# A change to a kernel

A Trainium2 kernel in raw Bass. Each change is traced through the code before it is run; then its result is given, and at the end why.

## The inputs

From the reference program:

~~~python
kernel_name = 'mk_xattn_ffn_d4_seqx_r8_3d7530'
~~~

The reference program's inputs, by name, type and shape:

~~~text
x: float32 [64, 64, 128]
ctx_1024: float32 [64, 64, 128]
L0_xattn_Wq: float32 [128, 128]
L0_xattn_bq: float32 [128]
L0_xattn_Wk: float32 [128, 128]
L0_xattn_bk: float32 [128]
L0_xattn_Wv: float32 [128, 128]
L0_xattn_bv: float32 [128]
L0_xattn_Wo: float32 [128, 128]
L0_xattn_bo: float32 [128]
L0_ffn_router_w: float32 [8, 128]
L0_ffn_expert_w1: float32 [8, 512, 128]
L0_ffn_expert_b1: float32 [8, 512]
L0_ffn_expert_w2: float32 [8, 128, 512]
L0_ffn_expert_b2: float32 [8, 128]
L1_xattn_Wq: float32 [128, 128]
L1_xattn_bq: float32 [128]
L1_xattn_Wk: float32 [128, 128]
L1_xattn_bk: float32 [128]
L1_xattn_Wv: float32 [128, 128]
L1_xattn_bv: float32 [128]
L1_xattn_Wo: float32 [128, 128]
L1_xattn_bo: float32 [128]
L1_ffn_router_w: float32 [16, 128]
L1_ffn_router_b: float32 [16]
L1_ffn_w1: float32 [16, 128, 512]
L1_ffn_b1: float32 [16, 512]
L1_ffn_w2: float32 [16, 512, 128]
L1_ffn_b2: float32 [16, 128]
L2_xattn_igate_w: float32 [8, 384]
L2_xattn_igate_b: float32 [8]
L2_xattn_fgate_w: float32 [8, 384]
L2_xattn_fgate_b: float32 [8]
L2_xattn_out_w: float32 [128]
L2_ffn_Wr: float32 [8, 128]
L2_ffn_W1: float32 [8, 128, 512]
L2_ffn_b1: float32 [8, 512]
L2_ffn_W2: float32 [8, 512, 128]
L2_ffn_b2: float32 [8, 128]
L2_ffn_fw1: float32 [128, 512]
L2_ffn_fb1: float32 [512]
L2_ffn_fw2: float32 [512, 128]
L2_ffn_fb2: float32 [128]
L3_xattn_Wq: float32 [128, 128]
L3_xattn_bq: float32 [128]
L3_xattn_Wk: float32 [128, 128]
L3_xattn_bk: float32 [128]
L3_xattn_Wv: float32 [128, 128]
L3_xattn_bv: float32 [128]
L3_xattn_Wo: float32 [128, 128]
L3_xattn_bo: float32 [128]
L3_ffn_w1: float32 [512, 128]
L3_ffn_conv_w: float32 [512, 1, 3]
L3_ffn_conv_b: float32 [512]
L3_ffn_w2: float32 [128, 512]
~~~

## The kernel

This version passes the check below. Parts that the changes do not touch are left out, as marked.

~~~python
import numpy as np
from contextlib import ExitStack
import concourse.bass as bass
from concourse import mybir
FP32 = mybir.dt.float32
BF16 = mybir.dt.bfloat16
I32 = mybir.dt.int32
U32 = mybir.dt.uint32
ALU = mybir.AluOpType
ACT = mybir.ActivationFunctionType
AX = mybir.AxisListType
B, S, C = 64, 64, 128
TOK = B * S
P = 128
TILES = TOK // P
GT = 4
GROUP = GT * P
NG = TILES // GT
PAIRS = GT
# ... lines 20 to 25 left out
class Chain:
    def __init__(self, engine, sem, per=0):
        self.engine, self.sem, self.per, self.base, self.n = engine, sem, per, 0, 0
# ... lines 29 to 34 left out
    def sync(self):
        self.engine.wait_ge(self.sem, self.base + self.n)
# ... lines 37 to 39 left out
class Kit:
    def __init__(self, nc, A, ctx):
        self.nc, self.A = nc, A
        sb = lambda name, shape, dt=FP32: ctx.enter_context(nc.sbuf_tensor(name, shape, dt))
        self.X = sb("residual", [P, TILES, C])
# ... lines 45 to 50 left out
        self.minus_half = sb("minus_half", [P, GT])
# ... lines 52 to 57 left out
    def passed(self, engine):
        engine.sem_inc(self.marks, 1)
def scoped(nc, stack, tag):
    sb = lambda name, shape, dt=FP32: stack.enter_context(nc.sbuf_tensor(f"{tag}_{name}", shape, dt))
    ps = lambda name, shape, dt=FP32: stack.enter_context(nc.psum_tensor(f"{tag}_{name}", shape, dt))
# ... lines 63 to 73 left out
def layernorm(nc, v, chain, x_group, xn, stats, mv, var, var_ready, rstd, rstd_ready, turn, passed):
# ... lines 75 to 77 left out
    passed(v)
# ... lines 79 to 81 left out
    nc.vector.tensor_scalar(var[:, :], mv[:, :, 1], LN_EPS, None, ALU.add).then_inc(var_ready, 1)
    v.wait_ge(rstd_ready, turn + 1)
    for j in range(GT):
        ins = nc.vector.tensor_scalar(xn[:, j, :], x_group(j), mv[:, j, 0:1], rstd[:, j:j + 1], ALU.subtract, ALU.mult)
    return ins
def inverse_root(nc, pool, var, var_ready, rstd, rstd_ready, minus_half, turn):
    pool.wait_ge(var_ready, turn + 1)
    nc.gpsimd.tensor_tensor(rstd[:, :], var[:, :], minus_half[:, :], ALU.pow).then_inc(rstd_ready, 1)
def load_x(kit):
    nc, A = kit.nc, kit.A
    with ExitStack() as st:
# ... lines 93 to 96 left out
        def _(v):
            nc.vector.memset(kit.minus_half[:, :], -0.5)
        @block.sync
        def _(sp):
            sp.dma_start(kit.X[:, :, :], A["x"].rearrange("(t p) c -> p t c", p=P)).then_inc(loaded, 16)
# ... lines 102 to 106 left out
def store_x(kit, out):
    nc = kit.nc
    with ExitStack() as st:
# ... lines 110 to 113 left out
        def _(sp):
            sp.dma_start(out.rearrange("(t p) c -> p t c", p=P), kit.X[:, :, :]).then_inc(stored, 16)
            sp.wait_ge(stored, 16)
def pipelined(engine, steps, count, step, loop_from, loop_to):
    assert (loop_to - loop_from) % 2 == 0
    def plain(a, b):
        for n in range(a, b):
            step(n, n % 2, lambda i: 0 <= i < count, lambda i, k: i >= k)
    plain(steps[0], loop_from)
    with engine.Fori(0, (loop_to - loop_from) // 2) as m:
        for u in range(2):
            step(m * 2 + (loop_from + u), (loop_from + u) % 2, lambda i: True, lambda i, k: True)
    plain(loop_to, steps[1])
def mha(kit, tag, experts=None):
    nc = kit.nc
    H, DH = 16, C // 16
    HH = H // 2
    VW = 2 * 2 * DH + 2
    with ExitStack() as st:
        sb, _, _ = scoped(nc, st, tag)
        QT, KT = sb("QT", [C, TOK]), sb("KT", [C, TOK])
        V2 = sb("V2", [P, TILES, 2 * HH // 2, VW])
        mha_project(kit, tag, experts, QT, KT, V2, DH, VW)
        mha_attend(kit, tag, QT, KT, V2, H, DH, HH, VW)
def mha_project(kit, tag, experts, QT, KT, V2, DH, VW):
    nc, A = kit.nc, kit.A
    NB = GROUP // S
    with ExitStack() as st:
# ... lines 142 to 146 left out
        cT = [sb(f"cT{i}", [C, NB, 2, S]) for i in range(2)]
        stats, mv, var, rstd = sb("stats", [P, GT, 6]), sb("mv", [P, GT, 2]), sb("var", [P, GT]), sb("rstd", [P, GT])
# ... lines 149 to 153 left out
        var_ready, rstd_ready, xn_ready, xT_ps, xnT_ready, q_ps, k_ps, v_ps, qT_ready, kT_ready, v_ready, dve, ones_set, bo_added = (
            sem(n) for n in "var_ready rstd_ready xn_ready xT_ps xnT_ready q_ps k_ps v_ps qT_ready kT_ready v_ready dve ones_set bo_added".split())
        X = kit.X
        results = Results(kit, experts, sb, sem) if experts else None
        block = st.enter_context(nc.Block())
        span = (-1, NG + 1)
        def run(engine, step):
            pipelined(engine, span, NG, step, 2, NG - 2)
        @block.sync
        def _(sp):
            for n in ("Wk", "Wv"):
                sp.dma_start(w[n][:, :], A[f"{tag}_{n}"]).then_inc(wkv_in, 16)
            def step(n, s, live, after):
                if live(n + 1):
                    if after(n + 1, 2):
                        sp.wait_ge(v_ps, 2 * n)
                    for twice in range(2):
                        sp.dma_start(cT[1 - s][:, :, twice, :], A["ctxT"][:, bass.ds((n + 1) * GROUP, GROUP)].rearrange(
                            "c (b s) -> c b s", s=S)).then_inc(ctx_in[1 - s], 16)
            run(sp, step)
        @block.gpsimd
        def _(pool):
            pool.wait_ge(rest_in, 16 * 5)
            if results:
                results.fetch(pool, 0, 0, lambda i, k: i >= k)
            def step(n, s, live, after):
# ... lines 180 to 188 stand in the diff
        def _(act):
            act.dma_start(half_mask[:, :], A["half_mask8"]).then_inc(rest_in, 16)
            for n in bias:
                act.dma_start(bias[n][:, :], A[f"{tag}_{n}"].rearrange("(c a) -> c a", a=1)).then_inc(rest_in, 16)
            act.dma_start(w["Wq"][:, :], A[f"{tag}_Wq"]).then_inc(rest_in, 16)
            act.dma_start(bo[:, :], A[f"{tag}_bo"].rearrange("(a c) -> a c", a=1).to_broadcast([P, C])).then_inc(rest_in, 16)
            act.wait_ge(rest_in, 16 * 5)
            def step(n, s, live, after):
                if live(n + 1):
                    act.wait_ge(k_ps, n + 2)
                    nc.scalar.activation(KT[:, bass.ds((n + 1) * GROUP, GROUP)], p_k[:, :], ACT.Identity, bias=bias["bk"][:, :]).then_inc(kT_ready, 1)
                if live(n - 1):
                    act.wait_ge(q_ps, n)
                    nc.scalar.activation(QT[:, bass.ds((n - 1) * GROUP, GROUP)], p_q[:, :], ACT.Identity, bias=bias["bq"][:, :]).then_inc(qT_ready, 1)
# ... lines 203 to 207 left out
        def _(v):
# ... lines 209 to 214 left out
            def values(g):
                for half in range(2):
                    v.wait_ge(v_ps, 2 * g + half + 1)
                    for b in range(4):
                        vin = p_v[half][:, C * b:C * b + C].rearrange("p (f i c) -> p i f c", f=2, c=2 * DH)
                        vout = V2[:, bass.ds(g * GT + 2 * half + b // 2, 1), 4 * (b % 2):4 * (b % 2) + 4, 0:4 * DH].squeeze(1)
# ... lines 221 to 224 left out
            def step(n, s, live, after):
                x = lambda j: X[:, bass.ds(n * GT + j, 1), :].squeeze(1)
                if live(n):
# ... lines 228 to 233 left out
                    kit.passed(v)
# ... lines 235 to 238 left out
                    nc.vector.tensor_scalar(var[:, :], mv[:, :, 1], LN_EPS, None, ALU.add).then_inc(var_ready, 1)
                if live(n + 1):
                    values(n + 1)
                if live(n):
                    v.wait_ge(rstd_ready, n + 1)
                    if after(n, 2):
                        v.wait_ge(xT_ps, n - 1)
                    for j in range(GT):
                        ins = nc.vector.tensor_scalar(xn[s][:, j, :], x(j), mv[:, j, 0:1], rstd[:, j:j + 1], ALU.subtract, ALU.mult)
                    ins.then_inc(xn_ready, 1)
            run(v, step)
        @block.tensor
        def _(pe):
            pe.wait_ge(wkv_in, 32)
            def step(n, s, live, after):
# ... lines 254 to 272 left out
                if live(n):
                    pe.wait_ge(xn_ready, n + 1)
# ... lines 275 to 280 left out
def mha_attend(kit, tag, QT, KT, V2, H, DH, HH, VW):
    nc, A = kit.nc, kit.A
    SCALE = DH ** -0.5
    with ExitStack() as st:
        sb, ps, sem = scoped(nc, st, tag + "_a")
        Wo, bv = sb("Wo", [C, C]), sb("bv", [C, 1])
        head_mask, fold = sb("head_mask", [P, HH]), sb("fold", [P, S])
        Qz = [sb(f"Qz{i}", [C, 2, 2, S]) for i in range(2)]
        Km = [sb(f"Km{i}", [C, 2, HH, S]) for i in range(2)]
# ... lines 290 to 300 left out
        X = kit.X
        block = st.enter_context(nc.Block())
        pair = lambda j: bass.ds(j * P, P)
        def run(engine, step):
            pipelined(engine, (-3, TILES + 3), TILES, step, 6, TILES - 4)
# ... lines 306 to 312 left out
        def _(pool):
            pool.wait_ge(consts_in, 64)
            def keys(j, s, after):
# ... lines 316 to 318 left out
                for b in range(2):
                    ins = nc.gpsimd.tensor_tensor(Km[s][:, b], kt[:, b].unsqueeze(1).to_broadcast([P, HH, S]),
                                                  head_mask[:, :].unsqueeze(2).to_broadcast([P, HH, S]), ALU.mult)
# ... lines 322 to 354 left out
        def _(v):
# ... lines 356 to 359 left out
            def subtract_max(j, s, after):
                v.wait_ge(s_ps, j + 1)
                s3 = p_s[s][:, :].rearrange("p (h k) -> p h k", k=S)
                nc.vector.tensor_reduce(mx[:, s, :], s3, AX.X, ALU.max).then_inc(mx_ready, 1)
# ... lines 364 to 368 left out
            def normalise(j, s, after):
# ... lines 370 to 376 left out
                for f in range(2):
                    q = slice(f * S, (f + 1) * S)
                    ins = nc.vector.tensor_tensor(
                        O[s][q, :, f, :].rearrange("p b (i a c) -> p b i a c", a=2, c=DH),
                        po[q, :, f * 2 * DH:(f + 1) * 2 * DH].rearrange("p (b i) (a c) -> p b i a c", b=2, c=DH),
                        r[q].rearrange("p (b i a) -> p b i a", b=2, a=2).unsqueeze(4).to_broadcast([S, 2, HH // 2, 2, DH]),
                        ALU.mult)
                ins.then_inc(o_ready, 1)
            def step(n, s, live, after):
                if live(n + 1):
                    subtract_max(n + 1, 1 - s, after)
                if live(n - 3):
                    v.wait_ge(y_ps, n - 2)
                    x = X[:, bass.ds(n - 3, 1), :].squeeze(1)
# ... lines 391 to 395 left out
        def _(pe):
            pe.wait_ge(consts_in, 64)
            pe.wait_ge(zeros_set, 4)
            def step(n, s, live, after):
# ... lines 400 to 411 left out
                if live(n - 1):
# ... lines 413 to 415 left out
                    for h in range(2):
                        pe.wait_ge(pT_ready, 2 * j + h + 1)
                        for i in range(4 * h, 4 * h + 4):
                            ins = nc.tensor.matmul(p_o[:, i * VW:(i + 1) * VW], PT[:, i * P:(i + 1) * P],
                                                   V2[:, bass.ds(j, 1), i, :].squeeze(1), start=True, stop=True)
# ... lines 421 to 439 left out
class Moe:
    def __init__(self, routed, cap, fallback, gates):
# ... lines 442 to 444 left out
        self.tiles = most + most % 2
# ... lines 446 to 457 left out
def moe(kit, tag):
    nc = kit.nc
    with ExitStack() as st:
        sb, _, _ = scoped(nc, st, tag)
        E = MOES[tag].experts
        kit.W1, kit.W2 = sb("w1", [C, E, FF]), sb("w2", [P, E, FK, C])
        kit.B1, kit.B2 = sb("b1", [P, E, FK]), sb("b2", [P, E, C])
# ... lines 465 to 469 left out
        r.tile_expert = sb("tile_expert", [1, MOES[tag].tiles], I32)
# ... lines 471 to 476 left out
def router(kit, tag, r):
    nc, A, m = kit.nc, kit.A, MOES[tag]
    E = m.routed
    with ExitStack() as st:
# ... lines 481 to 483 left out
        stats, mv, var, rstd = sb("stats", [P, GT, 6]), sb("mv", [P, GT, 2]), sb("var", [P, GT]), sb("rstd", [P, GT])
# ... lines 485 to 488 left out
        weights, var_ready, rstd_ready, xn_ready = sem("weights"), sem("var_ready"), sem("rstd_ready"), sem("xn_ready")
        xT_ps, xnT_ready, logits_ps, lg_read, topped, kept, dve = (
            sem(n) for n in ("xT_ps", "xnT_ready", "logits_ps", "lg_read", "topped", "kept", "dve"))
        N_WEIGHTS = 32
        X = kit.X
        block = st.enter_context(nc.Block())
        def run(engine, step):
            pipelined(engine, (0, NG + 1), NG, step, 2, NG)
# ... lines 497 to 502 left out
        def _(pool):
            def step(n, s, live, after):
                if live(n):
                    inverse_root(nc, pool, var, var_ready, rstd, rstd_ready, kit.minus_half, n)
            run(pool, step)
        @block.tensor
        def _(pe):
            pe.wait_ge(weights, N_WEIGHTS)
            def step(n, s, live, after):
# ... lines 512 to 519 left out
                if live(n):
                    pe.wait_ge(xn_ready, n + 1)
# ... lines 522 to 528 left out
        def _(act):
            def step(n, s, live, after):
                if live(n):
# ... lines 532 to 535 left out
                    act.wait_ge(xn_ready, n + 1)
                    nc.scalar.activation(kit.XN[:, bass.ds(n * GT, GT), :], xn[s][:, :, :], ACT.Copy).then_inc(kept, 1)
            run(act, step)
        @block.vector
        def _(v):
            v.wait_ge(weights, N_WEIGHTS)
            LN = 2
            def step(n, s, live, after):
                x = lambda j: X[:, bass.ds(n * GT + j, 1), :].squeeze(1)
                if live(n):
# ... lines 546 to 554 left out
                    nc.vector.tensor_scalar(var[:, :], mv[:, :, 1], LN_EPS, None, ALU.add).then_inc(var_ready, 1)
# ... lines 556 to 561 left out
                if live(n):
                    v.wait_ge(rstd_ready, n + 1)
# ... lines 564 to 568 left out
                    ins.then_inc(xn_ready, 1)
                if live(n - 1):
# ... lines 571 to 582 left out
                    tiles = bass.ds(m * GT, GT)
                    nc.vector.tensor_copy(r.values[:, tiles, :], top[:, :, 0:TOP_K])
                    nc.vector.tensor_copy(r.logits[:, tiles, :], lg[:, :, :])
                    nc.vector.tensor_copy(r.chosen[:, tiles, :], top_i[:, :, 0:TOP_K]).then_inc(topped, 1)
            run(v, step)
def plan(kit, tag, r):
    nc, A, m = kit.nc, kit.A, MOES[tag]
    E, R, T = m.experts, m.routed, TILES
    with ExitStack() as st:
# ... lines 592 to 621 left out
        def _(v):
# ... lines 623 to 684 left out
            n = m.tiles
            c.step(tt(le[:, :, :], cum[0:1, :].unsqueeze(1).to_broadcast([1, n, E]), iota[0:1, 0:n].unsqueeze(2).to_broadcast([1, n, E]), ALU.is_le))
            c.step(nc.vector.tensor_reduce(te[:, :], le[:, :, :], AX.X, ALU.add))
            c.done(ts(r.tile_expert[:, :], te[:, :], float(E - 1), None, ALU.min))
            for k in range(TOP_K):
                c.step(nc.vector.tensor_reduce(kp[:, k, :], M[k][:, :, :].rearrange("p e t -> p t e"), AX.X, ALU.add))
                c.step(tt(pos[:, :, :], M[k][:, :, :], row[:, :, :], ALU.mult))
                c.step(nc.vector.tensor_reduce(sl[:, k, :], pos[:, :, :].rearrange("p e t -> p t e"), AX.X, ALU.add))
# ... lines 693 to 704 left out
            else:
                c.step(nc.vector.tensor_reduce(es[:, :], ex[:, :, :], AX.X, ALU.add))
# ... lines 707 to 722 left out
def dispatch(kit, tag, r):
    nc = kit.nc
    with ExitStack() as st:
# ... lines 726 to 731 left out
        def _(v):
            with v.Fori(0, NG) as g:
                for j in range(GT):
                    v.wait_ge(sent[j], 32 * g)
                    nc.vector.tensor_copy(rows[:, j, :], kit.XN[:, bass.ds(g * GT + j, 1), :].squeeze(1))
                    nc.vector.tensor_copy(where[:, j, :], r.slot_out[:, bass.ds(g * GT + j, 1), :].squeeze(1)).then_inc(staged[j], 1)
        @block.gpsimd
        def _(pool):
            with pool.Fori(0, NG) as g:
                for j in range(GT):
                    pool.wait_ge(staged[j], g + 1)
                    kit.passed(pool)
# ... lines 744 to 747 left out
            for j in range(GT):
                pool.wait_ge(sent[j], 32 * NG)
def run_experts(kit, tag, r):
    nc, m = kit.nc, MOES[tag]
    T = m.tiles
    HALF = FF // 2
    with ExitStack() as st:
# ... lines 755 to 765 left out
        def expert(engine, i):
            return engine.value_load(r.tile_expert[0:1, bass.ds(i, 1)], min_val=0, max_val=m.experts - 1)
        def steps(engine, body):
            body(0, 0, 0, True)
            body(1, 1, 0, True)
            with engine.Fori(0, (T - 2) // 2) as n:
# ... lines 772 to 774 left out
        def _(sp):
            def load(i, s, half, first):
                if not first:
                    sp.wait_ge(x_ps, i - 1)
                sp.dma_start(xin[:, s, :], kit.packed[bass.ds(i * P, P), :]).then_inc(in_done[s], 16)
            steps(sp, load)
        @block.gpsimd
        def _(pool):
            pool.wait_ge(*experts)
            def weights(i, s, half, first):
# ... lines 785 to 787 left out
                nc.gpsimd.tensor_copy(w1[s][:, HALF:], kit.W1[:, bass.ds(e, 1), HALF:].squeeze(1)).then_inc(w1b_ready, 1)
                if not first:
                    pool.wait_ge(hb_ready, i - 1)
                nc.gpsimd.tensor_copy(b1[:, s, :], kit.B1[:, bass.ds(e, 1), :].squeeze(1)).then_inc(b1_ready, 1)
            steps(pool, weights)
        @block.scalar
        def _(act):
            act.wait_ge(*experts)
            def weights(i, s, half, first):
# ... lines 797 to 799 left out
                nc.scalar.activation(w1[s][:, :HALF], kit.W1[:, bass.ds(e, 1), :HALF].squeeze(1), ACT.Copy).then_inc(w1a_ready, 1)
# ... lines 801 to 804 left out
            def send(i, s, half):
                act.wait_ge(y_ready, i + 1)
                act.dma_start(kit.expert_out[bass.ds(i * P, P), :], y[:, s, :]).then_inc(out_done[s], 16)
# ... lines 808 to 827 left out
        def _(v):
# ... lines 829 to 840 left out
            def add_b2(i, s, half, first=False):
# ... lines 842 to 845 left out
                nc.vector.tensor_tensor(y[:, s, :], p_y[s][:, 0:C], kit.B2[:, bass.ds(e, 1), :].squeeze(1), ALU.add).then_inc(y_ready, 1)
# ... lines 847 to 865 left out
        def _(pe):
# ... lines 867 to 880 left out
            def down(i, s, first=False):
# ... lines 882 to 885 left out
                for k in range(FK):
                    ins = nc.tensor.matmul(p_y[s][:, 0:C], hT[s][:, k, :], kit.W2[:, bass.ds(e, 1), k, :].squeeze(1),
# ... lines 888 to 907 left out
class Results:
    def __init__(self, kit, tag, sb, sem):
        self.kit, self.nc, self.rows_there = kit, kit.nc, MOES[tag].tiles * P
# ... lines 911 to 914 left out
    def stage(self, g, s):
        self.nc.vector.tensor_copy(self.where[s][:, :, :], self.kit.slot_back[:, bass.ds(g * GT, GT), :]).then_inc(self.staged, 1)
    def add(self, v, g, s, live):
        nc, X = self.nc, self.kit.X
        if live(g + 1):
            self.stage(g + 1, 1 - s)
        for k in range(TOP_K):
            for j in range(GT):
                if k == 0:
                    v.wait_ge(self.here[s][j], 16 * (g - s) + 32)
                t = bass.ds(g * GT + j, 1)
                x = X[:, t, :].squeeze(1)
                ins = nc.vector.scalar_tensor_tensor(x, self.rows[s][:, j, k, :], self.kit.gate[:, k, t], x, ALU.mult, ALU.add)
            if k == 0:
                ins.then_inc(self.halved, 1)
# ... lines 930 to 935 stand in the diff
            pool.wait_ge(self.added, g - 1)
        self.kit.passed(pool)
        for j in range(GT):
            for k in range(TOP_K):
                self.nc.gpsimd.indirect_dma_start(
                    out=self.rows[s][:, j, k, :], out_offset=None, in_=self.kit.expert_out[0:self.rows_there, :],
                    in_offset=bass.IndirectOffsetOnAxis(ap=self.where[s][:, j, k:k + 1], axis=0)).then_inc(self.here[s][j], 16)
def attention(kit, tag, experts):
    nc, A = kit.nc, kit.A
    SCALE = C ** -0.5
    NB = GROUP // S
    with ExitStack() as st:
# ... lines 948 to 952 left out
        stats, mv, var, rstd = sb("stats", [P, GT, 6]), sb("mv", [P, GT, 2]), sb("var", [P, GT]), sb("rstd", [P, GT])
        xn = [sb(f"xn{i}", [P, GT, C]) for i in range(2)]
        xnT = sb("xnT", [C, TOK])
        QT, KT, V = ([sb(f"{n}{i}", shape) for i in range(2)] for n, shape in (("QT", [C, GROUP]), ("KT", [C, GROUP]), ("V", [S, NB * C])))
        Pm, mx, su, rs = sb("Pm", [P, PAIRS, S]), sb("mx", [P, PAIRS]), sb("su", [P, PAIRS]), sb("rs", [P, PAIRS])
# ... lines 958 to 960 left out
        kv_in, rest_in, dve, var_ready, rstd_ready = (sem(n) for n in ("kv_in", "rest_in", "dve", "var_ready", "rstd_ready"))
        ctx_in = [sem(f"ctx_in{i}") for i in range(2)]
        (xn_ready, xT_ps, xnT_ready, q_ps, k_ps, v_ps, qT_ready, kT_ready, v_ready, s_ps, mx_ready, d_ready, e_ready, sums, p_ready, t_ps,
         pT_ready, a_ps, a_ready, y_ps, y_added, bo_added) = (sem(n) for n in (
             "xn_ready xT_ps xnT_ready q_ps k_ps v_ps qT_ready kT_ready v_ready s_ps mx_ready d_ready e_ready sums p_ready t_ps "
             "pT_ready a_ps a_ready y_ps y_added bo_added").split())
        X = kit.X
        results = Results(kit, experts, sb, sem)
        block = st.enter_context(nc.Block())
        group, tiles = lambda n: bass.ds(n * GROUP, GROUP), lambda n: bass.ds(n * GT, GT)
        def run(engine, step):
            pipelined(engine, (-2, NG + 2), NG, step, 3, NG - 3)
# ... lines 973 to 987 left out
        @block.gpsimd
        def _(pool):
            pool.wait_ge(rest_in, 96)
            results.fetch(pool, 0, 0, lambda i, k: i >= k)
            def step(n, s, live, after):
# ... lines 993 to 1001 stand in the diff
        def _(act):
            act.wait_ge(rest_in, 96)
            def step(n, s, live, after):
                t = 1 - s
                if live(n - 1):
# ... lines 1007 to 1026 left out
        def _(v):
# ... lines 1028 to 1030 left out
            def step(n, s, live, after):
                x = lambda j: X[:, bass.ds((n + 2) * GT + j, 1), :].squeeze(1)
                wide = lambda t: t[:, :].unsqueeze(2).to_broadcast([P, PAIRS, S])
                if live(n - 1):
                    v.wait_ge(s_ps, n)
                    s3 = p_st[:, 0:PAIRS * S].rearrange("p (j k) -> p j k", k=S)
                    nc.vector.tensor_reduce(mx[:, :], s3, AX.X, ALU.max).then_inc(mx_ready, 1)
# ... lines 1038 to 1041 left out
                if live(n + 2):
# ... lines 1043 to 1047 left out
                    kit.passed(v)
# ... lines 1049 to 1052 left out
                    ts(var[:, :], mv[:, :, 1], LN_EPS, None, ALU.add).then_inc(var_ready, 1)
# ... lines 1054 to 1058 left out
                if live(n - 1):
                    v.wait_ge(e_ready, n)
                    nc.vector.tensor_reduce(su[:, :], Pm[:, :, :], AX.X, ALU.add).then_inc(sums, 1)
# ... lines 1062 to 1071 left out
                if live(n + 2):
                    v.wait_ge(rstd_ready, n + 3)
                    if after(n + 2, 2):
                        v.wait_ge(xT_ps, n + 1)
                    for j in range(GT):
                        ins = ts(xn[s][:, j, :], x(j), mv[:, j, 0:1], rstd[:, j:j + 1], ALU.subtract, ALU.mult)
                    ins.then_inc(xn_ready, 1)
                if live(n - 2):
# ... lines 1080 to 1082 left out
                    xg = X[:, tiles(m), :]
                    tt(xg, xg, p_y[:, :].rearrange("p (t c) -> p t c", c=C), ALU.add).then_inc(y_added, 1)
            run(v, step)
        @block.tensor
        def _(pe):
            pe.wait_ge(rest_in, 96)
            pe.wait_ge(kv_in, 32)
            def step(n, s, live, after):
                t = 1 - s
                if live(n - 1):
# ... lines 1093 to 1096 left out
                    kit.passed(pe)
                    for b in range(NB):
# ... lines 1099 to 1102 left out
                if live(n):
# ... lines 1104 to 1109 left out
                    kit.passed(pe)
                    for b in range(NB):
                        ins = nc.tensor.matmul(p_v[0:S, b * C:(b + 1) * C], cT[s][:, b * S:(b + 1) * S], w["Wv"][:, :], start=True, stop=True)
                    ins.then_inc(v_ps, 1)
                if live(n - 2):
# ... lines 1115 to 1119 left out
                    kit.passed(pe)
                    for b in range(NB):
                        ins = nc.tensor.matmul(p_a[:, b * S:(b + 1) * S], V[s][:, b * C:(b + 1) * C], PT[:, b * S:(b + 1) * S], start=True, stop=True)
                    ins.then_inc(a_ps, 1)
                if live(n + 1):
                    pe.wait_ge(xn_ready, n + 2)
# ... lines 1126 to 1138 left out
                if live(n - 1):
                    pe.wait_ge(p_ready, n)
                    kit.passed(pe)
                    for j in range(PAIRS):
# ... lines 1143 to 1150 left out
def mlstm(kit, tag, experts):
    nc = kit.nc
    H, DH = 8, 16
    HH = H // 2
    VW = 2 * 2 * DH + 2
    with ExitStack() as st:
# ... lines 1157 to 1160 left out
        en = sb("en", [P, TILES, 2 * HH])
        mlstm_gates(kit, tag, experts, QT, KT, V2, gm, M, en, H, DH, HH, VW)
        mlstm_attend(kit, tag, QT, KT, V2, gm, M, en, H, DH, HH, VW)
def mlstm_gates(kit, tag, experts, QT, KT, V2, gm, M, en, H, DH, HH, VW):
    nc, A = kit.nc, kit.A
    NB = GROUP // S
    FAR = -1e30
    with ExitStack() as st:
# ... lines 1169 to 1172 left out
        hoh, foh = sb("hoh", [H, HH]), sb("foh", [H, 2])
        c2 = [sb(f"c2_{i}", [P, NB, C]) for i in range(2)]
        stats, mv, var, rstd = sb("stats", [P, GT, 6]), sb("mv", [P, GT, 2]), sb("var", [P, GT]), sb("rstd", [P, GT])
# ... lines 1176 to 1179 left out
        nm = sb("nm", [P, NB, 2, S])
        head_rows = sb("head_rows", [P, HH])
        p_x = [ps(f"p_x{i}", [P, 512]) for i in range(2)]
        p_g, p_n = ps("p_g", [P, 512]), ps("p_n", [P, 512])
        keys_in, weights = sem("keys_in"), sem("weights")
        c2_in = [sem(f"c2_in{i}") for i in range(2)]
        (set_up, var_ready, rstd_ready, xn_ready, xT_ps, xnT_ready, g_ps, fi_ready, na_ready, exp_ready, l_ready, scanned,
         m_ready, nm_ready, n_ps, en_ready, v_ready, dve) = (sem(n) for n in (
             "set_up var_ready rstd_ready xn_ready xT_ps xnT_ready g_ps fi_ready na_ready exp_ready l_ready scanned "
             "m_ready nm_ready n_ps en_ready v_ready dve").split())
        N_WEIGHTS, SET_UP = 16 * 6, 11
        X = kit.X
        results = Results(kit, experts, sb, sem)
# ... lines 1193 to 1199 stand in the diff
            col = lambda name: A[name].rearrange("(c a) -> c a", a=1)
            for dst, src in ((gate_w[:, :, :], A[f"{tag}_gate_w"]), (ib[:, :], col(f"{tag}_igate_b")), (fb[:, :], col(f"{tag}_fgate_b")),
                             (half_mask[:, :], A["half_mask16"]), (hoh[:, :], A["head_of_half"]), (foh[:, :], A["half_of_head"])):
                sp.dma_start(dst, src).then_inc(weights, 16)
            sp.dma_start(KT[:, :], A["ctxT"]).then_inc(keys_in, 16)
            def step(n, s, live, after):
# ... lines 1206 to 1212 left out
        @block.gpsimd
        def _(pool):
            pool.wait_ge(weights, N_WEIGHTS)
            pool.wait_ge(set_up, SET_UP)
            results.fetch(pool, 0, 0, lambda i, k: i >= k)
# ... lines 1218 to 1231 stand in the diff
            act.wait_ge(weights, N_WEIGHTS)
            def step(n, s, live, after):
                if live(n - 1):
                    act.wait_ge(g_ps, n)
                    if after(n - 1, 2):
                        act.wait_ge(m_ready, n - 2)
                    nc.scalar.activation(f_[1 - s][:, :], p_g[32:40, :], ACT.Identity, bias=fb[:, :])
                    nc.scalar.activation(i_[1 - s][:, :], p_g[0:H, :], ACT.Identity, bias=ib[:, :]).then_inc(fi_ready, 1)
                if live(n - 1):
                    act.wait_ge(na_ready, n)
                    nc.scalar.activation(na[:, :], na[:, :], ACT.Exp).then_inc(exp_ready, 1)
                    act.wait_ge(exp_ready, n)
                    nc.scalar.activation(na[:, :], na[:, :], ACT.Ln, bias=1.0).then_inc(l_ready, 1)
# ... lines 1245 to 1255 stand in the diff
        def _(v):
            tt, ts, stt = nc.vector.tensor_tensor, nc.vector.tensor_scalar, nc.vector.scalar_tensor_tensor
            at = 0
            def setup(ins):
                nonlocal at
                at += 1
                ins.then_inc(set_up, 1)
                v.wait_ge(set_up, at)
# ... lines 1264 to 1270 left out
            setup(nc.vector.memset(nm[:, :, :, :], 0.0))
            setup(nc.vector.memset(head_rows[:, :], 0.0))
            v.wait_ge(weights, N_WEIGHTS)
            setup(nc.vector.tensor_copy(head_rows[0:H, :], hoh[:, :]))
            setup(tt(gate_w[:, 1, :], gate_w[:, 1, :], gate_w[:, 2, :], ALU.add))
            assert at == SET_UP
            results.stage(0, 0)
            def step(n, s, live, after):
                x = lambda j: X[:, bass.ds(n * GT + j, 1), :].squeeze(1)
                if live(n):
# ... lines 1281 to 1285 left out
                    kit.passed(v)
# ... lines 1287 to 1290 left out
                    ts(var[:, :], mv[:, :, 1], LN_EPS, None, ALU.add).then_inc(var_ready, 1)
                    v.wait_ge(c2_in[s], 16 * (n - s) + 32)
                    hm = half_mask[:, :].rearrange("p (f i c) -> p i f c", f=2, c=2 * DH)
                    for b in range(NB):
                        ins = tt(V2[:, bass.ds(n * NB + b, 1), :, 0:4 * DH].squeeze(1).rearrange("p i (f c) -> p i f c", f=2),
                                 c2[s][:, b, :].rearrange("p (f i c) -> p i f c", f=2, c=2 * DH), hm, ALU.mult)
                    ins.then_inc(v_ready, 1)
                if live(n - 1):
                    v.wait_ge(fi_ready, n)
                    if after(n - 1, 1):
                        v.wait_ge(m_ready, n - 1)
                    stt(na[:, :], f_[1 - s][:, :], -1.0, f_[1 - s][:, :], ALU.mult, ALU.min).then_inc(na_ready, 1)
                if live(n):
                    v.wait_ge(rstd_ready, n + 1)
                    if after(n, 2):
                        v.wait_ge(xT_ps, n - 1)
                    for j in range(GT):
                        ins = ts(xn[s][:, j, :], x(j), mv[:, j, 0:1], rstd[:, j:j + 1], ALU.subtract, ALU.mult)
                    ins.then_inc(xn_ready, 1)
                if live(n - 1):
# ... lines 1311 to 1320 left out
                    if after(m, 1):
                        v.wait_ge(nm_ready, m)
                    stt(low[:, :], cs[:, :], -1.0, M[:, group(m)], ALU.mult, ALU.subtract).then_inc(m_ready, 1)
            run(v, step)
        @block.tensor
        def _(pe):
            pe.wait_ge(weights, N_WEIGHTS)
            pe.wait_ge(keys_in, 16)
            pe.wait_ge(set_up, SET_UP)
            def step(n, s, live, after):
                if live(n - 1):
                    m = n - 1
                    if after(m, 1):
                        pe.wait_ge(fi_ready, m)
                    pe.wait_ge(xnT_ready, m + 1)
                    kit.passed(pe)
                    nc.tensor.matmul(p_g[:, :], gate_w[:, 1, :], KT[:, group(m)], start=True, stop=False)
                    nc.tensor.matmul(p_g[:, :], gate_w[:, 0, :], QT[:, group(m)], start=False, stop=True).then_inc(g_ps, 1)
                if live(n):
                    pe.wait_ge(xn_ready, n + 1)
                    if after(n, 2):
                        pe.wait_ge(xnT_ready, n - 1)
# ... lines 1343 to 1352 stand in the diff
                    ins.then_inc(n_ps, 1)
            run(pe, step)
def mlstm_attend(kit, tag, QT, KT, V2, gm, M, en, H, DH, HH, VW):
    nc, A = kit.nc, kit.A
    EPS = 1e-6
    N = 2 * HH
    with ExitStack() as st:
        sb, ps, sem = scoped(nc, st, tag + "_a")
        out_w = sb("out_w", [P, C // 2])
        head_mask = sb("head_mask", [P, HH])
        pick = sb("pick", [P, 2, S])
        hoh, foh = sb("hoh", [H, HH]), sb("foh", [H, 2])
# ... lines 1365 to 1368 left out
        Km = [sb(f"Km{i}", [C, 2, HH, S]) for i in range(2)]
        left = [sb(f"left{i}", [P, 2, 2, S]) for i in range(2)]
        right = [sb(f"right{i}", [P, 2, HH, S]) for i in range(2)]
# ... lines 1372 to 1377 left out
        minus_half, ln_eps = sb("minus_half", [P, N]), sb("ln_eps", [P, 1])
# ... lines 1379 to 1381 left out
        (set_up, qz_ready, km_ready, left_ready, right_ready, d_ps, q_ps, e_ready, c_ready, t_ps, cT_ready, o_ps, o_read, dve,
         hv_ready, hr_ready, hn_ready, y_ps, y_added, sums_ready, scaled) = (sem(n) for n in (
             "set_up qz_ready km_ready left_ready right_ready d_ps q_ps e_ready c_ready t_ps cT_ready o_ps o_read dve "
             "hv_ready hr_ready hn_ready y_ps y_added sums_ready scaled").split())
        N_CONSTS = 16 * 8
        SET_UP = 15
        X = kit.X
        block = st.enter_context(nc.Block())
        pair = lambda j: bass.ds(j * P, P)
        def run(engine, step):
            pipelined(engine, (-3, TILES + 5), TILES, step, 8, TILES - 4)
# ... lines 1393 to 1403 left out
        def _(pool):
            pool.wait_ge(consts_in, N_CONSTS)
            pool.wait_ge(set_up, SET_UP)
            def moving(j, s, after):
# ... lines 1408 to 1410 left out
                for b in range(2):
                    ins = nc.gpsimd.tensor_tensor(right[s][0:H, b], b3(gm)[:, b].unsqueeze(1).to_broadcast([H, HH, S]),
                                                  hoh[:, :].unsqueeze(2).to_broadcast([H, HH, S]), ALU.mult)
# ... lines 1414 to 1416 left out
                for b in range(2):
                    ins = nc.gpsimd.tensor_tensor(Km[s][:, b], b3(KT)[:, b].unsqueeze(1).to_broadcast([C, HH, S]),
                                                  head_mask[:, :].unsqueeze(2).to_broadcast([C, HH, S]), ALU.mult)
                ins.then_inc(km_ready, 1)
            def weigh(j, s, after):
# ... lines 1422 to 1424 left out
                nc.gpsimd.tensor_tensor(hh[:, s].rearrange("p (b h) c -> p b (h c)", h=HH), hs[:, s].rearrange("p (b h) c -> p b (h c)", h=HH),
                   out_w[:, :].unsqueeze(1).to_broadcast([P, 2, C // 2]), ALU.mult).then_inc(hn_ready, 1)
            def step(n, s, live, after):
                if live(n + 3):
                    moving(n + 3, 1 - s, after)
                if live(n - 2):
# ... lines 1431 to 1433 left out
                    nc.gpsimd.tensor_tensor(hr[:, s, :], hv[:, s, :], minus_half[:, :], ALU.pow).then_inc(hr_ready, 1)
# ... lines 1435 to 1438 left out
        def _(act):
            act.wait_ge(consts_in, N_CONSTS)
            act.wait_ge(set_up, SET_UP)
# ... lines 1442 to 1474 left out
        def _(v):
            tt, ts, stt = nc.vector.tensor_tensor, nc.vector.tensor_scalar, nc.vector.scalar_tensor_tensor
            at = 0
            def setup(ins):
                nonlocal at
                at += 1
                ins.then_inc(set_up, 1)
                v.wait_ge(set_up, at)
# ... lines 1483 to 1487 left out
            for i in range(2):
                setup(tt(left[i][0:H], left[i][0:H], foh[:, :].unsqueeze(1).unsqueeze(3).to_broadcast([H, 2, 2, S]), ALU.add))
                setup(tt(right[i][32:40], right[i][32:40], hoh[:, :].unsqueeze(1).unsqueeze(3).to_broadcast([H, 2, HH, S]), ALU.add))
            setup(nc.vector.memset(minus_half[:, :], -0.5))
            setup(nc.vector.memset(ln_eps[:, :], LN_EPS))
            setup(ts(en[:, :, :], en[:, :, :], EPS, None, ALU.add))
            setup(nc.vector.tensor_copy(ident2[:, :, :], pick[0:S, 0, :].unsqueeze(1).to_broadcast([S, 2, S])))
            setup(nc.vector.tensor_copy(later[:, :, :], later32[:, :].unsqueeze(1).to_broadcast([S, N, S])))
            assert at == SET_UP
# ... lines 1497 to 1503 left out
            def normalise(j, s, after):
# ... lines 1505 to 1514 left out
                own(stt(n2[:, :], n2[:, :], EPS, en[:, bass.ds(j, 1), :].squeeze(1), ALU.add, ALU.max))
                own(nc.vector.reciprocal(nrm[:, :], n2[:, :]))
                for f in range(2):
                    q = slice(f * S, (f + 1) * S)
                    ins = tt(raw[q].rearrange("p (h a) c -> p h a c", a=2),
                             po[q, :, f * 2 * DH:(f + 1) * 2 * DH].rearrange("p h (a c) -> p h a c", c=DH),
                             nrm[q].rearrange("p (h a) -> p h a", a=2).unsqueeze(3).to_broadcast([S, HH, 2, DH]), ALU.mult)
                ins.then_inc(o_read, 1)
                v.wait_ge(o_read, j + 1)
                own(nc.vector.tensor_reduce(total[:, :], raw[:, :, :], AX.X, ALU.add))
# ... lines 1525 to 1529 left out
                nc.vector.tensor_reduce(hv[:, s, :], sq[:, :, :], AX.X, ALU.add).then_inc(sums_ready, 1)
# ... lines 1531 to 1535 left out
            def step(n, s, live, after):
# ... lines 1537 to 1540 left out
                if live(n - 5):
                    v.wait_ge(y_ps, n - 4)
                    x = X[:, bass.ds(n - 5, 1), :].squeeze(1)
# ... lines 1544 to 1548 left out
        def _(pe):
            pe.wait_ge(set_up, SET_UP)
            def step(n, s, live, after):
                if live(n + 1):
# ... lines 1553 to 1557 left out
                    kit.passed(pe)
# ... lines 1559 to 1570 left out
                if live(n - 1):
# ... lines 1572 to 1575 left out
                    for i in range(4):
                        ins = nc.tensor.matmul(p_o[:, i * VW:(i + 1) * VW], CT[:, i * P:(i + 1) * P],
                                               V2[:, bass.ds(2 * j + i // 2, 1), i % 2, :].squeeze(1), start=True, stop=True)
# ... lines 1579 to 1586 left out
                if live(n - 4):
# ... lines 1588 to 1591 left out
                    kit.passed(pe)
                    for b in range(2):
                        for f in range(2):
                            ins = nc.tensor.matmul(p_y[b * S:(b + 1) * S, f * 64:f * 64 + 64], pick[:, f, :],
                                                   hh[:, s, b * HH:(b + 1) * HH, :], start=True, stop=True)
# ... lines 1597 to 1610 left out
def quantise_tokens(kit, tag, xT, w1t, w2q, wmean, identb, conv_b, TAPS, ROUND):
    nc, A = kit.nc, kit.A
    with ExitStack() as st:
# ... lines 1614 to 1617 left out
        stats, mv, var, rstd = sb("stats", [P, GT, 6]), sb("mv", [P, GT, 2]), sb("var", [P, GT]), sb("rstd", [P, GT])
# ... lines 1619 to 1622 left out
        weights, w_ps, set_up, dve = sem("weights"), sem("w_ps"), sem("set_up"), sem("dve")
        var_ready, rstd_ready, xn_ready, max_ready, rounded, xq_ready, xT_ps, xT_ready = (
            sem(n) for n in "var_ready rstd_ready xn_ready max_ready rounded xq_ready xT_ps xT_ready".split())
        N_WEIGHTS = 16 * 6
        X = kit.X
        block = st.enter_context(nc.Block())
        def run(engine, step):
            pipelined(engine, (0, NG + 1), NG, step, 2, NG)
# ... lines 1631 to 1639 left out
        def _(pool):
            def step(n, s, live, after):
                if live(n):
                    inverse_root(nc, pool, var, var_ready, rstd, rstd_ready, kit.minus_half, n)
            run(pool, step)
        @block.vector
        def _(v):
# ... lines 1647 to 1649 left out
            def step(n, s, live, after):
                x = lambda j: X[:, bass.ds(n * GT + j, 1), :].squeeze(1)
                if live(n):
# ... lines 1653 to 1656 left out
                    kit.passed(v)
# ... lines 1658 to 1661 left out
                    ts(var[:, :], mv[:, :, 1], LN_EPS, None, ALU.add).then_inc(var_ready, 1)
                if live(n - 1):
                    t = 1 - s
                    v.wait_ge(max_ready, n)
                    tt(xn[t][:, :, :], xn[t][:, :, :], wide(ascale[t]), ALU.mult).then_inc(xn_ready, 1)
                    v.wait_ge(xn_ready, n)
                    ts(xn[t][:, :, :], xn[t][:, :, :], ROUND, ROUND, ALU.add, ALU.subtract).then_inc(rounded, 1)
                if live(n):
                    v.wait_ge(rstd_ready, n + 1)
                    if after(n, 2):
                        v.wait_ge(xq_ready, n - 1)
                    for j in range(GT):
                        ins = ts(xn[s][:, j, :], x(j), mv[:, j, 0:1], rstd[:, j:j + 1], ALU.subtract, ALU.mult)
                    ins.then_inc(dve, 1)
                    v.wait_ge(dve, DVE_STEPS * n + 3)
                    nc.vector.tensor_reduce(amax[:, :], xn[s][:, :, :], AX.X, ALU.max, apply_absolute_value=True).then_inc(dve, 1)
# ... lines 1678 to 1683 left out
            def setup(ins):
                nonlocal at
                at += 1
                ins.then_inc(set_up, 1)
                v.wait_ge(set_up, at)
# ... lines 1689 to 1707 left out
        def _(act):
            def step(n, s, live, after):
                if live(n - 1):
# ... lines 1711 to 1718 left out
                    nc.scalar.activation(xT[:, bass.ds((n - 1) * GROUP, GROUP)], p_x[t][:, :], ACT.Copy).then_inc(xT_ready, 1)
            run(act, step)
        @block.tensor
        def _(pe):
# ... lines 1723 to 1732 left out
            pe.wait_ge(set_up, 2)
            nc.tensor.matmul(p_w[:, 0:2], kit.ones[:, :], wsum[:, :], start=True, stop=True).then_inc(w_ps, 1)
def quantised_products(kit, tag, xT, w1t, w2q, wmean, identb, conv_b, TAPS, ROUND):
    nc = kit.nc
    with ExitStack() as st:
# ... lines 1738 to 1747 left out
        set_up, dve, max_ready = sem("set_up"), sem("dve"), sem("max_ready")
        xs_ready, h_ps, hb_ready, s_ready, scaled, hq_ready, hT_ps, hT_ready, y_ps, y_added = (
            sem(n) for n in "xs_ready h_ps hb_ready s_ready scaled hq_ready hT_ps hT_ready y_ps y_added".split())
        X = kit.X
# ... lines 1752 to 1755 left out
        def _(pool):
            pool.wait_ge(set_up, 3)
# ... lines 1758 to 1770 left out
        def _(v):
            tt, ts, stt = nc.vector.tensor_tensor, nc.vector.tensor_scalar, nc.vector.scalar_tensor_tensor
            for i in range(2):
                nc.vector.memset(xs[i][:, :, :], 0.0).then_inc(set_up, 1)
            nc.vector.memset(minus_round[:, :], -ROUND).then_inc(set_up, 1)
            DVE_STEPS = 2
            def quantise(j, s, after):
                one = lambda t: t[:, s:s + 1]
                v.wait_ge(s_ready, j + 1)
                nc.vector.tensor_reduce(one(hmax), h[s][:, :], AX.X, ALU.max, apply_absolute_value=True).then_inc(max_ready, 1)
# ... lines 1781 to 1787 left out
            def step(n, s, live, after):
# ... lines 1789 to 1794 left out
                if live(n - 2):
# ... lines 1796 to 1799 left out
                    stt(x, p_y[s][:, 0:C], y_scale[:, bass.ds(j, 1)], x, ALU.mult, ALU.add).then_inc(y_added, 1)
# ... lines 1801 to 1804 left out
        def _(act):
            act.wait_ge(set_up, 3)
# ... lines 1807 to 1867 left out
        kit = Kit(nc, A, ctx)
# ... lines 1869 to 1942 left out
~~~

## The check

Each version is built for the chip and then run in the instruction-level simulator with its race detector on. The run must end, and the outputs must be finite and agree with the reference within bounds. A version can fail by a data race, a semaphore race, a deadlock, NaN or inf, wrong values, a read of memory that it has not written, or a refusal by the build. The simulator fills memory that was never written with NaN and refuses most reads of bytes that still belong to an earlier tile.

## Change 1, to the kernel above

~~~diff
--- before.py
+++ after.py
@@ -180,9 +180,10 @@
                 if results and live(n + 1) and not (isinstance(n, int) and n < 0):
                     results.fetch(pool, n + 1, 1 - s, after)
                 if live(n):
-                    xg = X[:, bass.ds(n * GT, GT), :]
                     inverse_root(nc, pool, var, var_ready, rstd, rstd_ready, kit.minus_half, n)
-                    pool.wait_ge(xn_ready, n + 1)
+                if live(n - 1):
+                    xg = X[:, bass.ds((n - 1) * GT, GT), :]
+                    pool.wait_ge(xn_ready, n)
                     nc.gpsimd.tensor_tensor(xg, xg, bo[:, :].unsqueeze(1).to_broadcast([P, GT, C]), ALU.add).then_inc(bo_added, 1)
             run(pool, step)
         @block.scalar
@@ -930,6 +931,7 @@
                 v.wait_ge(self.halved, g + 1)
         ins.then_inc(self.added, 1)
         v.wait_ge(self.added, g + 1)
+        self.kit.passed(v)
     def fetch(self, pool, g, s, after):
         pool.wait_ge(self.staged, g + 1)
         if after(g, 2):
@@ -993,9 +995,10 @@
                 if live(n + 3):
                     results.fetch(pool, n + 3, 1 - s, after)
                 if live(n + 2):
-                    xg = X[:, tiles(n + 2), :]
                     inverse_root(nc, pool, var, var_ready, rstd, rstd_ready, kit.minus_half, n + 2)
-                    pool.wait_ge(xn_ready, n + 3)
+                if live(n + 1):
+                    xg = X[:, tiles(n + 1), :]
+                    pool.wait_ge(xn_ready, n + 2)
                     nc.gpsimd.tensor_tensor(xg, xg, bo[:, :].unsqueeze(1).to_broadcast([P, GT, C]), ALU.add).then_inc(bo_added, 1)
             run(pool, step)
         @block.scalar
@@ -1193,7 +1196,7 @@
         block = st.enter_context(nc.Block())
         group = lambda n: bass.ds(n * GROUP, GROUP)
         def run(engine, step):
-            pipelined(engine, (0, NG + 2), NG, step, 4, NG - 2)
+            pipelined(engine, (0, NG + 3), NG, step, 5, NG - 1)
         @block.sync
         def _(sp):
             row = lambda name, parts, n: A[name].rearrange("(a c) -> a c", a=1).to_broadcast([parts, n])
@@ -1218,14 +1221,14 @@
             def step(n, s, live, after):
                 if live(n + 1):
                     results.fetch(pool, n + 1, 1 - s, after)
-                if live(n):
-                    inverse_root(nc, pool, var, var_ready, rstd, rstd_ready, kit.minus_half, n)
-                if live(n - 1):
-                    pool.wait_ge(m_ready, n)
-                    if after(n - 1, 1):
-                        pool.wait_ge(n_ps, n - 1)
+                if live(n - 2):
+                    pool.wait_ge(m_ready, n - 1)
+                    if after(n - 2, 1):
+                        pool.wait_ge(n_ps, n - 2)
                     nc.gpsimd.tensor_tensor(nm[0:H, :, :, :], low[:, :].rearrange("h (b s) -> h b s", s=S).unsqueeze(2).to_broadcast([H, NB, 2, S]),
                                             foh[:, :].unsqueeze(1).unsqueeze(3).to_broadcast([H, NB, 2, S]), ALU.mult).then_inc(nm_ready, 1)
+                if live(n):
+                    inverse_root(nc, pool, var, var_ready, rstd, rstd_ready, kit.minus_half, n)
             run(pool, step)
         @block.scalar
         def _(act):
@@ -1245,11 +1248,9 @@
                 if live(n):
                     act.wait_ge(xT_ps, n + 1)
                     nc.scalar.activation(QT[:, group(n)], p_x[s][:, :], ACT.Copy).then_inc(xnT_ready, 1)
-                if live(n - 2):
-                    act.wait_ge(n_ps, n - 1)
-                    if not after(n - 2, 1):
-                        act.wait_ge(set_up, SET_UP)
-                    nc.scalar.activation(en[:, bass.ds((n - 2) * GT, GT), :].rearrange("p j h -> p (j h)"), p_n[:, 0:PAIRS * 2 * HH],
+                if live(n - 3):
+                    act.wait_ge(n_ps, n - 2)
+                    nc.scalar.activation(en[:, bass.ds((n - 3) * GT, GT), :].rearrange("p j h -> p (j h)"), p_n[:, 0:PAIRS * 2 * HH],
                                          ACT.Exp).then_inc(en_ready, 1)
             run(act, step)
         @block.vector
@@ -1343,10 +1344,10 @@
                     for j in range(GT):
                         ins = nc.tensor.transpose(p_x[s][:, j * P:(j + 1) * P], xn[s][:, j, :], kit.ident[:, :])
                     ins.then_inc(xT_ps, 1)
-                if live(n - 2):
-                    pe.wait_ge(nm_ready, n - 1)
-                    if after(n - 2, 1):
-                        pe.wait_ge(en_ready, n - 2)
+                if live(n - 3):
+                    pe.wait_ge(nm_ready, n - 2)
+                    if after(n - 3, 1):
+                        pe.wait_ge(en_ready, n - 3)
                     kit.passed(pe)
                     for b in range(NB):
                         ins = nc.tensor.matmul(p_n[:, b * HH:(b + 1) * HH], nm[:, b], head_rows[:, :], start=True, stop=True)
~~~

### Trace

1. The hunks, in order.
 - (a) `mha_project` pool: the `bo` add to `X` moves from group n to group n-1; its wait becomes `xn_ready, n`.
 - (b) `Results.add`: a `kit.passed(v)` after the `added` wait.
 - (c) `attention` pool: the `bo` add moves from group n+2 to n+1, with wait `xn_ready, n + 2`.
 - (d) `mlstm_gates` run: span (0, NG+2) becomes (0, NG+3), loop 4..NG-2 becomes 5..NG-1.
 - (e) `mlstm_gates` pool: the `nm` product moves from group n-1 to n-2 and goes ahead of `inverse_root`; semaphores `m_ready`, `n_ps`, `nm_ready`, `rstd_ready`.
 - (f) `mlstm_gates` activation: the `en` step moves from group n-2 to n-3; the first-trip `set_up` wait is dropped.
 - (g) `mlstm_gates` PE: the `p_n` matmuls move from group n-2 to n-3.

2. Constants: TOK = 4096, TILES = 32, GT = 4, NG = 8.

3. Hunk (a), coverage. Span (-1, 9) gives n = -1..8, with the loop over 2..5. `live(n - 1)` holds at n = 1..8, so groups 0..7 each receive the add once. In the loop n-1 is 1..4, in range. The wait for group n-1 is `xn_ready` ≥ n, the count reached when groups 0..n-1 are normalised. Counts agree.

4. Hunk (a), hazard. Could the pool now overwrite `rstd` too early, since `inverse_root` for group n runs before the wait on `xn_ready` n? The write waits for `var_ready` ≥ n+1. Vector issues the `var` write of group n after the `xn` instructions of group n-1, which read `rstd`. The Trainium skill's PSUM page calls the VectorE queue strict FIFO, and the VectorE page says the next op normally waits for the pipeline to empty, with held and unheld starts as a nuance. The stats chain ahead of `var` also stands between (partly left out). The `X` region written, group n-1, is not what Vector touches for group n. No fault shows.

5. Hunk (c). Span (-2, 10) gives n = -2..9, loop 3..4. `live(n + 1)` holds at n = -1..6, groups 0..7. At n = 3 the group is 4 and the wait is `xn_ready` ≥ 5, which Vector reaches at its step 2 (group n+2 = 4). The residual add of group n-2 in Vector comes three steps after the pool's add of that group; its `bo_added` wait would lie among lines 1080 to 1082, which are left out. Pool step n needs nothing from Vector later than `var_ready` n+3 and `staged` n+4, both of Vector step n or earlier. Vector at step n needs `rstd_ready` n+3, given by pool step n before the delayed add. No cycle appears.

6. Hunk (b). `passed` is `engine.sem_inc(self.marks, 1)`. No printed line waits on `marks`; it moves no data. It closes.

7. Hunk (d). n = 0..10, loop over n = 5, 6 with parity (5+u) % 2, matching n % 2. Within the loop all `live` are true: n+1 reaches 7, n-3 reaches 3, all within 0..7. `after(n - 3, 1)` at n = 5 asks 2 ≥ 1, true. The tail n = 7..10 covers group 7 of `live(n - 3)` at n = 10. The sync engine's step lies in lines 1206 to 1212, left out; its index cannot be checked.

8. Hunk (f). Does dropping `act.wait_ge(set_up, SET_UP)` free the `en` write from the set-up memsets? The activation waits for `n_ps` ≥ 1, which PE raises only after its own `pe.wait_ge(set_up, SET_UP)`. The order is carried through PE, so nothing is lost.

9. Hunks (e) and (g), early trips. Pool n = 0 and 1: `live(n - 2)` is false, so `fetch(1)`, `inverse_root(0)`, then `fetch(2)`, `inverse_root(1)`. `rstd_ready` = 2. Pool n = 2: `nm` for group 0 waits `m_ready` ≥ 1, raised by Vector at step 1 (m = n-1 = 0). At Vector step 1 the write of `low` for m = 0 needs no `nm_ready`. `after(0, 1)` is false, so no `n_ps` wait. `nm_ready` = 1, then `inverse_root(2)` gives `rstd_ready` = 3.

10. Pool n = 3: `fetch(4)`, then `nm` for group 1. It waits `m_ready` ≥ 2, raised by Vector at step 2 (m = 1, which waits `nm_ready` ≥ 1, present). `after(1, 1)` is true, so `pool.wait_ge(n_ps, n - 2)` asks for `n_ps` ≥ 1. Only afterwards comes `inverse_root(3)`, the fourth increment of `rstd_ready`.

11. Who raises `n_ps` to 1? PE's `ins.then_inc(n_ps, 1)` under `live(n - 3)`, first true at PE step 3. Does PE reach it before needing something from pool step 3? The PE step body is ordered: `live(n - 1)` with the `p_g` matmuls, then `live(n)` with `pe.wait_ge(xn_ready, n + 1)` and the transposes into `p_x`, then `live(n - 3)`. At n = 3 PE must pass `xn_ready` ≥ 4 first.

12. `xn_ready` = 4 comes from Vector step 3, where `v.wait_ge(rstd_ready, n + 1)` asks for `rstd_ready` ≥ 4 before the four `xn` instructions. The only printed source of that fourth increment is `inverse_root(3)` in pool step 3, behind the `n_ps` wait on the same in-order queue. So pool waits for PE, PE for Vector, Vector for pool.

13. Is there another way out? Before the change, pool step n ran `inverse_root(n)` ahead of the `n_ps` wait, so PE step n could pass its transposes and then raise `n_ps`. Now `inverse_root` stands behind it, and PE's `p_n` moved one step later in the same measure as the pool's `nm`. The wait at step 3 therefore always names PE's own step 3. No printed line increments `n_ps`, `xn_ready` or `rstd_ready` elsewhere. n = 3 lies in the unrolled prologue (0..4) and its values do not depend on timing.

14. Weighing. Hunks (a), (b), (c) and (f) hold on the printed lines, and (d) is in range. The cycle of (e) with (g) at the fourth step of `mlstm_gates` is certain on every schedule: pool stuck at `n_ps` ≥ 1, PE at `xn_ready` ≥ 4, Vector at `rstd_ready` ≥ 4. The forecast is a deadlock there, before any value can come out wrong.

Verdict before the run: it deadlocks (chance of passing: 3 in 100).

### Result

The version deadlocked.

~~~text
DeadlockException: Deadlock detected!
simulate(): machine quiescent with 10 timeline(s) still parked — deadlock:
  Core 0: PL waits for PE, PE waits for DVE, DVE waits for PL.
  The program has branches, so an instruction said to be still to come may never run.
  Core 0: PL is stuck at I-6678 (TensorTensor, kernel.py:1228): L2_xattn_g_n_ps (Sem120) is 0 and must be >= 1. PE I-7433 (Matmult, kernel.py:1353) would add 1, but comes 13 instructions after I-7419, where PE is stuck; 7 more instructions would add to it.
  Core 0: PE is stuck at I-7419 (EventSemaphore, just before kernel.py:1345): L2_xattn_g_xn_ready (Sem109) is 3 and must be >= 4. DVE I-7123 (TensorScalarPtr, kernel.py:1309) would add 1, but comes 4 instructions after I-7119, where DVE is stuck; 4 more instructions would add to it.
  Core 0: DVE is stuck at I-7119 (EventSemaphore, just before kernel.py:1309): L2_xattn_g_rstd_ready (Sem108) is 3 and must be >= 4. PL I-6680 (TensorTensor, kernel.py:89) would add 1, but comes 1 instruction after I-6678, where PL is stuck; 4 more instructions would add to it.
  Core 0: ACT is stuck at I-6827 (Activation, kernel.py:1
~~~

## Trying a fix

Steps 10 to 12 found this: PL at `n_ps` 0 of 1, PE at `xn_ready` 3 of 4, DVE at `rstd_ready` 3 of 4. Hunk (e)'s order is the fault. `inverse_root(n)` must precede the pool's `n_ps` wait; the later group for `nm` can stay.

~~~diff
--- before.py
+++ after.py
@@ -1222,4 +1222,6 @@
                 if live(n + 1):
                     results.fetch(pool, n + 1, 1 - s, after)
+                if live(n):
+                    inverse_root(nc, pool, var, var_ready, rstd, rstd_ready, kit.minus_half, n)
                 if live(n - 2):
                     pool.wait_ge(m_ready, n - 1)
@@ -1228,6 +1230,4 @@
                     nc.gpsimd.tensor_tensor(nm[0:H, :, :, :], low[:, :].rearrange("h (b s) -> h b s", s=S).unsqueeze(2).to_broadcast([H, NB, 2, S]),
                                             foh[:, :].unsqueeze(1).unsqueeze(3).to_broadcast([H, NB, 2, S]), ALU.mult).then_inc(nm_ready, 1)
-                if live(n):
-                    inverse_root(nc, pool, var, var_ready, rstd, rstd_ready, kit.minus_half, n)
             run(pool, step)
         @block.scalar
~~~

At step n `inverse_root(n)` now frees Vector's `xn`, then PE's transposes and `p_n` for group n-3, which raises `n_ps` to n-2 for the pool. Vector's later `nm_ready` wait for n-1 is met by that same pool step, so no cycle remains. No count or space changes. The left-out sync step under the new loop bounds, and races that the deadlock hid, are the remaining risks; both look small. Chance of passing: 88 in 100.

The patched version passed the check.

The passing run, in the simulator and not on a chip, confirms that the new order opens the cycle; it proves no other hunk alone. The patch cures the fault and adds no needless order. It gives up the product's place ahead of `inverse_root`, not its later group. "`inverse_root(n)` must precede" is too strong: on the printed lines, PE's `p_n` block ahead of its `xn_ready` wait also opens the cycle.

## Why change 1 failed

The deciding rule, from the code and the message, is that each engine's stream meets its waits in the order written. Before the change `inverse_root` stood ahead of the pool's `n_ps` wait, so the work that PE needed first was already issued. A chip would hang too (not run): the Trainium skill's debugging page lists an unsatisfiable set of semaphore waits as a cause of hangs.

The trace in hindsight. Steps 10 to 12 decided it, and they hold: the three needs and the three engines of the printed cycle are those the trace named; the message shows ACT stuck as well. Step 13 rightly put the stop in the unrolled trips. Step 5 leaned on unseen lines for the `bo_added` wait and for the Vector step in which `staged` is raised, step 4 on partly unseen stats lines, and step 7 left the sync step open. The patched version keeps the moved `bo` adds, the dropped `set_up` wait and the new span, so the simulator's check accepts those together; it settles nothing about a chip.

To carry over. When a change moves a wait ahead of other work in one engine's pipelined step, check, from the first trip where it applies, whether the awaited increment stands, on its own engine, behind a wait that needs the work now delayed, either directly or through further engines as here.
